# A change to a kernel

A Trainium2 kernel in raw Bass. Each change is traced through the code before it is run; then its result is given, and at the end why.

## The inputs

From the reference program:

~~~python
kernel_name = 'mk_early_fusion_embed_d1_tok_img768_r4_80bb74'
~~~

The reference program's inputs, by name, type and shape:

~~~text
x: float32 [32, 3, 96, 96]
x_txt: int32 [32, 32]
L0_tok_W: float32 [192, 3840]
L0_tok_b: float32 [192]
L0_tok_gamma: float32 [192]
L0_tok_beta: float32 [192]
L0_txt_weight: float32 [50257, 192]
L0_attn_qkv_w: float32 [576, 192]
L0_attn_qkv_b: float32 [576]
L0_attn_proj_w: float32 [192, 192]
L0_attn_proj_b: float32 [192]
L0_ffn_f_know: float32 [128, 192, 128]
L0_ffn_r_know: float32 [128, 128, 192]
L0_ffn_W_fk: float32 [192, 64]
L0_ffn_b_fk: float32 [64]
L0_ffn_W_rk: float32 [192, 64]
L0_ffn_b_rk: float32 [64]
L0_ffn_emb_fk: float32 [128, 64]
L0_ffn_emb_rk: float32 [128, 64]
~~~

## The kernel

This version passes the check below. Parts that the changes do not touch are left out, as marked.

~~~python
from contextlib import ExitStack
import numpy as np
import concourse.bass as bass
from concourse import mybir
F32 = mybir.dt.float32
BF16 = mybir.dt.bfloat16
I32 = mybir.dt.int32
U32 = mybir.dt.uint32
U16 = mybir.dt.uint16
ALU = mybir.AluOpType
ACT = mybir.ActivationFunctionType
AX = mybir.AxisListType
BATCH, CHANNELS, IMAGE, PATCH = 32, 3, 96, 16
D = 192
HALF = D // 2
# ... lines 16 to 19 left out
S = NPATCH + NTEXT
T = BATCH * S
QUADS = BATCH // 4
BLOCK_F = 8 * 8 * CHANNELS
HEADS, HD, TOPK = 12, 16, 32
HH = HEADS // 2
ROWS = HH * S // 4
# ... lines 27 to 32 left out
P = 128
NT = T // P
SPILL = T * K4 // P
# ... lines 36 to 42 left out
PT = HEADS * (HD + 1)
# ... lines 44 to 47 left out
GROUP = 4
# ... lines 49 to 56 left out
def build(nc, a_x, l_x, text_ids, w_shift_a, w_shift_l, w_mid_a, w_mid_l, tok_vec, tok_bias, vocab,
          w_qkv, qk_bias, row_vec, w_proj, f_know, r_know, w_route, route_bias, emb, out):
    ctx = ExitStack()
    with ctx:
        def sb(name, shape, dt=F32):
            return ctx.enter_context(nc.sbuf_tensor(name, shape, dt))
        sem = {}
# ... lines 64 to 67 left out
        h0 = dram("h0", [T, D])
        h1 = dram("h1", [T, D])
# ... lines 70 to 73 left out
        ident = sb("ident", [P, P])
# ... lines 75 to 83 left out
        half_cols = sb("half_cols", [P, 2])
        iota_e = sb("iota_e", [P, NE])
        iota_t = sb("iota_t", [P, max(SPILLS)])
        head_mask = sb("head_mask", [HALF, HH])
        early = sb("early", [P, 38 * D])
        wa = early[:, 0:16 * D].rearrange("p (s d) -> p s d", d=D)
        wl = early[:, 16 * D:24 * D].rearrange("p (s d) -> p s d", d=D)
        wma = early[:, 24 * D:28 * D].rearrange("p (s d) -> p s d", d=D)
        wml = early[:, 28 * D:30 * D].rearrange("p (s d) -> p s d", d=D)
        text = early[:, 30 * D:38 * D].rearrange("p (s d) -> p s d", d=D)
        m_w = early[:, 0:DEPTH * GROUP * 2 * P].rearrange("p (g t f) -> p g t f", g=DEPTH, t=GROUP)
        m_x = early[:, DEPTH * GROUP * 2 * P:DEPTH * GROUP * (2 * P + D)].rearrange("p (g t f) -> p g t f", g=DEPTH, t=GROUP)
# ... lines 96 to 103 stand in the diff
        emb_n = sb("emb_n", [P, 2, DS])
        emb_t = sb("emb_t", [P, 2 * NE])
        shared_from = nc.sbuf_base
        zero = sb("zero", [P, ZERO_W])
        ids = sb("ids", [P, 8], I32)
        xa = sb("xa", [P, 4, HALO, HALO])
        xl = sb("xl", [P, 4, HALO, HALO // 2])
        tokT = sb("tokT", [HALF, 2, 4 * NPATCH])
        tok = sb("tok", [2 * NPATCH, D])
        tok2 = sb("tok2", [2 * NPATCH, D])
        tstat = sb("tstat", [2 * NPATCH, 8])
        tmv = sb("tmv", [2 * NPATCH, 4])
        hb = sb("hb", [S, 2, D])
        hbr = sb("hbr", [S, 2, D])
        hbp = sb("hbp", [S, 2, D])
        stat = sb("stat", [S, 8])
        mv = sb("mv", [S, 6])
# ... lines 121 to 127 stand in the diff
        o = sb("o", [S, D])
        work = sb("work", [ROWS, 2, 8, S])
        tru = sb("tru", [ROWS, 2, 8, S])
        top8 = sb("top8", [ROWS, 8, 8])
        sc1 = sb("sc1", [ROWS, 2, 8, S])
        sc2 = sb("sc2", [ROWS, 8, S])
        smax = sb("smax", [ROWS, 8])
        srec = sb("srec", [S, HEADS])
        pT = sb("pT", [S, 2, HH * S])
        oT = sb("oT", [HALF, 2, S])
        h1b = sb("h1b", [S, 2, D])
# ... lines 139 to 156 left out
        emb_s = sb("emb_s", [P, 2, DS])
        emb_m = sb("emb_m", [P, 8])
# ... lines 159 to 184 left out
        m_halves = m_quarters[:, :, 0:4:3, :]
        m_h = sb("m_h", [P, DEPTH, GROUP, R])
        m_y = sb("m_y", [P, DEPTH, GROUP, D])
        m_yh = m_y[:].rearrange("p g t f -> p (g t f)")[:, 0:DEPTH * GROUP * R].rearrange("p (g t f) -> p g t f", g=DEPTH, t=GROUP)
        bank = [ctx.enter_context(nc.psum_tensor(f"bank{i}", [P, 512], F32)) for i in range(8)]
        turn_bank = [bank[0], bank[1], bank[6], bank[7]]
        ps_pred = bank[0:2]
        ps_true = bank[2:4]
        ps_front, ps_vp, ps_pt, ps_eo = bank[4], bank[5], bank[6], bank[7]
        for name in (
            "consts", "weights_in", "biases_in", "zeroed", "slots_zeroed", "ids_in", "text_in", "text_out",
# ... lines 196 to 202 stand in the diff
            *[f"t_in{d}" for d in range(DEPTH)], "t_stat", "t_aggr", "t_eps", "t_rstd", "t_shift", "t_norm", "t_turn", "t_xt", "t_qmm",
            "t_qd", "t_logit", "t_peak", "t_index", "t_marked", "t_exped", "t_hot", "t_seen", "t_pos", "t_placed",
            "t_weights", "fresh", "base_steps",
            "base_products", "tiles_known",
            "halves_cleared", "slot_steps0", "slot_steps1", "slots_known0", "slots_known1", "sent0", "sent1",
            *[f"got{d}" for d in range(DEPTH)], "sum_steps1", "sum_steps2", "summed1", "summed2",
            *[f"spread{d}" for d in range(DEPTH)], "r_in",
            "res_in0", "res_in1", *[f"out_done{d}" for d in range(DEPTH)], "pool_steps",
            *[f"{n}{d}" for d in range(DEPTH) for n in ("m_in", "h_in", "m_out", "m_over", "m_w")],
            *[f"{n}{r}" for r in range(2) for n in ("m_turn", "m_xt", "m_mm", "m_done")],
        ):
# ... lines 214 to 231 left out
        def runs(b, lo, hi):
            return not is_static(b) or lo <= b <= hi
# ... lines 234 to 267 left out
        def logits_of(i):
            return bank[(2, 5, 6, 7)[i % 4]][:, 0:2 * NE].rearrange("p (r n) -> p r n", r=2)
        h0_pairs = h0.rearrange("(q s) d -> q s d", s=S)
        @block.sync
        def _(sp):
# ... lines 273 to 292 left out
            def load_residual(b, par):
                if runs(b, 2, BATCH):
                    sp.wait_ge(sem["hbp_done"], b - 1)
                sp.dma_start(hbr[:, par, :], h0[bass.ds(b * S, S), :]).then_inc(sem[f"hbr_in{par}"], 16)
            sp.dma_start(tok_row[:], tok_vec).then_inc(sem["biases_in"], 16)
            sp.dma_start(tok_b[:], tok_bias).then_inc(sem["biases_in"], 16)
            sp.dma_start(qkv[:], w_qkv).then_inc(sem["biases_in"], 16)
            sp.dma_start(qk_b[:], qk_bias).then_inc(sem["biases_in"], 16)
            sp.dma_start(row_b[:], row_vec).then_inc(sem["biases_in"], 16)
            sp.dma_start(wp[:], w_proj).then_inc(sem["biases_in"], 16)
            sp.dma_start(w_rt[:], w_route).then_inc(sem["biases_in"], 16)
            sp.dma_start(rt_b[:], route_bias).then_inc(sem["biases_in"], 16)
            sp.dma_start(emb_n[:], emb).then_inc(sem["biases_in"], 16)
# ... lines 306 to 319 left out
            def store_h1(b, par):
                sp.wait_ge(sem["h1_done"], b + 1)
                sp.dma_start(h1[bass.ds(b * S, S), :], h1b[:, par, :]).then_inc(sem[f"h1_out{par}"], 16)
            slots_flat = slots_x.rearrange("(p s) d -> p (s d)", p=P)
            slots_g_flat = [rows.rearrange("(p s) d -> p (s d)", p=P) for rows in slots_g]
# ... lines 325 to 360 left out
            def load_spill(matrices, rows, j, d):
                numbers = nc.values_load_multi_w_load_instructions(
                    tile_e[0:1, bass.ds((j - MAIN) * GROUP, GROUP)], engines=[mybir.EngineType.SP], min_val=0, max_val=NE - 1,
                    skip_runtime_bounds_check_because="tile_e is a count of matrices, cut off at NE - 1")[1]
                for t, e in enumerate(numbers):
                    sp.dma_start(m_w[0:rows, d, t:t + 1, 0:matrices.shape[2]],
# ... lines 367 to 392 left out
            def load_sums(g, n):
# ... lines 394 to 397 left out
                rows = slots_g[g][n * GROUP * P:(n + 1) * GROUP * P, :]
                sp.dma_start(m_h[:, d], rows.rearrange("(p t) d -> p t d", p=P)).then_inc(sem[f"h_in{d}"], 16)
# ... lines 400 to 419 left out
        def _(pool):
            nc.gpsimd.memset(ident[:], 0.0)
# ... lines 422 to 433 left out
            nc.gpsimd.memset(head_mask[:], 1.0).then_inc(sem["c_memset"], 1)
            pool.wait_ge(sem["c_memset"], 1)
            nc.gpsimd.affine_select(out=ident[:], in_=ident[:], compare_op=ALU.not_equal, fill=1.0, base=0,
# ... lines 437 to 442 left out
            nc.gpsimd.affine_select(out=head_mask[:], in_=head_mask[:], compare_op=ALU.is_ge, fill=0.0, base=0,
                                    pattern=[[-HD, HH]], channel_multiplier=1).then_inc(sem["c_select"], 1)
            pool.wait_ge(sem["c_select"], 1)
            nc.gpsimd.affine_select(out=head_mask[:], in_=head_mask[:], compare_op=ALU.is_ge, fill=0.0, base=HD - 1,
                                    pattern=[[HD, HH]], channel_multiplier=-1)
            nc.gpsimd.iota(iota_e[:], pattern=[[1, NE]], base=0, channel_multiplier=0,
                           allow_small_or_imprecise_dtypes=True)
            nc.gpsimd.iota(iota_t[:], pattern=[[1, max(SPILLS)]], base=0, channel_multiplier=0,
                           allow_small_or_imprecise_dtypes=True).then_inc(sem["consts"], 1)
            pool.wait_ge(sem["ids_in"], 16)
            for g in range(8):
                nc.gpsimd.indirect_dma_start(text[:, g, :], None, vocab,
                                             bass.IndirectOffsetOnAxis(ids[:, g:g + 1], 0)).then_inc(sem["text_in"], 16)
            def residual(b, par):
# ... lines 457 to 472 stand in the diff
                nc.gpsimd.tensor_tensor(tmv[:, 2:3], tmv[:, 1:2], eps_col[0:n, :], ALU.add).then_inc(sem["emb_eps"], 1)
                pool.wait_ge(sem["emb_eps"], p + 1)
                nc.gpsimd.tensor_tensor(tmv[:, 3:4], tmv[:, 2:3], minus_half[0:n, :], ALU.pow).then_inc(sem["emb_rstd"], 1)
            def embed_affine(p):
                n = 2 * NPATCH
                pool.wait_ge(sem["emb_norm"], p + 1)
                nc.gpsimd.tensor_tensor(tok[:], tok[:], tok_row[0:n, 0, :], ALU.mult).then_inc(sem["emb_gamma"], 1)
                pool.wait_ge(sem["emb_gamma"], p + 1)
                if runs(p, 1, BATCH):
                    pool.wait_ge(sem["emb_out"], p * 32)
                nc.gpsimd.tensor_tensor(tok2[:], tok[:], tok_row[0:n, 1, :], ALU.add).then_inc(sem["emb_done"], 1)
            def rstd(b):
                n = mv.shape[0]
                pool.wait_ge(sem["ln_aggr"], b + 1)
                nc.gpsimd.tensor_tensor(mv[:, 4:5], mv[:, 0:1], minus_one[0:n, :], ALU.mult)
                nc.gpsimd.tensor_tensor(mv[:, 2:3], mv[:, 1:2], eps_col[0:n, :], ALU.add).then_inc(sem["ln_eps"], 1)
                pool.wait_ge(sem["ln_eps"], b + 1)
                nc.gpsimd.tensor_tensor(mv[:, 3:4], mv[:, 2:3], minus_half[0:n, :], ALU.pow).then_inc(sem["ln_eps2"], 1)
                pool.wait_ge(sem["ln_eps2"], b + 1)
# ... lines 492 to 502 stand in the diff
            def slot(b, m):
                par = m % 2
                if runs(b, 1, BATCH):
                    pool.wait_ge(sem["gap_done"], b)
                    if runs(b, 3, BATCH):
                        pool.wait_ge(sem["pt_mm"], 2 * b - 4)
                    nc.gpsimd.tensor_tensor(sc1[:, 1 - par], work[:, 1 - par], tru[:, 1 - par], ALU.add).then_inc(sem["masked"], 1)
                if runs(b, 0, BATCH - 2):
                    spread(b + 1, 1 - par)
                if runs(b, 1, BATCH):
                    pool.wait_ge(sem["smax_done"], b)
                    if runs(b, 2, BATCH):
# ... lines 515 to 520 stand in the diff
                    residual(b - 1, 1 - par)
                if par == 1 and runs(b, 0, BATCH - 5):
                    embed_rstd(pair(b, m, 2))
                    embed_affine(pair(b, m, 2))
            slots_of(pool, slot)
            def t_rstd(i):
                mv2 = t_mv[:, i % 2, :]
                pool.wait_ge(sem["t_aggr"], i + 1)
                if i >= 2:
                    pool.wait_ge(sem["t_norm"], i - 1)
                nc.gpsimd.tensor_tensor(mv2[:, 1:2], mv2[:, 1:2], eps_col[:], ALU.add).then_inc(sem["t_eps"], 1)
                pool.wait_ge(sem["t_eps"], i + 1)
                nc.gpsimd.tensor_tensor(mv2[:, 2:3], mv2[:, 1:2], minus_half[:], ALU.pow).then_inc(sem["t_rstd"], 1)
                pool.wait_ge(sem["t_rstd"], i + 1)
                nc.gpsimd.tensor_scalar(mv2[:, 3:4], mv2[:, 0:1], mv2[:, 2:3], -1.0, ALU.mult, ALU.mult).then_inc(sem["t_shift"], 1)
            def t_one_hot(i):
                if i >= 2:
                    pool.wait_ge(sem["t_pos"], i - 1)
                if i >= 1:
                    pool.wait_ge(sem["t_hot"], i)
                    if i == PARTS[1][0]:
                        nc.gpsimd.tensor_tensor(seen_before[:], t_seen[:, (i - 1) % 2, 1], t_hot[:, (i - 1) % 3, 1], ALU.add)
                        nc.gpsimd.memset(t_seen[:, i % 2, 1], 0.0)
                        nc.gpsimd.tensor_tensor(t_seen[:, i % 2, 0], t_seen[:, (i - 1) % 2, 0], t_hot[:, (i - 1) % 3, 0], ALU.add).then_inc(sem["t_seen"], 1)
                    else:
                        nc.gpsimd.tensor_tensor(t_seen[:, i % 2], t_seen[:, (i - 1) % 2], t_hot[:, (i - 1) % 3], ALU.add).then_inc(sem["t_seen"], 1)
# ... lines 547 to 556 left out
            nc.gpsimd.tensor_tensor(t_seen[:, NT % 2], t_seen[:, (NT - 1) % 2], t_hot[:, (NT - 1) % 3], ALU.add).then_inc(sem["t_seen"], 1)
# ... lines 558 to 600 left out
        def _(act):
            def copy_xt(b, par):
                act.wait_ge(sem["xt_mm"], b + 1)
                if runs(b, 2, BATCH):
                    act.wait_ge(sem["v_mm"], b - 1)
                nc.scalar.activation(xnT[:, par], ps_front[0:HALF, 0:2 * S].rearrange("p (c s) -> p c s", c=2),
                                     ACT.Copy).then_inc(sem["xt_copied"], 1)
            def embed_bias(p):
                act.wait_ge(sem["emb_mm"], p + 1)
                if runs(p, 1, QUADS):
                    act.wait_ge(sem["emb_turned"], 2 * p)
                for e in range(2):
                    last = nc.scalar.activation(tokT[:, e, :], ps_eo[0:HALF, e * 4 * NPATCH:(e + 1) * 4 * NPATCH],
                                                ACT.Identity, bias=tok_b[:, e:e + 1])
                last.then_inc(sem["emb_bias"], 1)
            def embed_copy(p):
# ... lines 617 to 622 stand in the diff
                    last = nc.scalar.activation(qk[:, par, o, :], ps_front[0:HALF, (2 + o) * S:(3 + o) * S],
                                                ACT.Identity, bias=qk_b[:, o:o + 1])
                last.then_inc(sem["qk_copied"], 1)
            def copy_scores(b, par):
                if runs(b, 2, BATCH):
                    act.wait_ge(sem["masked"], b - 1)
                act.wait_ge(sem["score_mm"], b + 1)
                for g in range(2):
                    nc.scalar.activation(work[:, par, 4 * g:4 * g + 4, :],
                                         ps_pred[g][0:ROWS, 0:4 * S].rearrange("p (c s) -> p c s", c=4), ACT.Copy)
                for g in range(2):
                    last = nc.scalar.activation(tru[:, par, 4 * g:4 * g + 4, :],
                                                ps_true[g][0:ROWS, 0:4 * S].rearrange("p (c s) -> p c s", c=4), ACT.Copy)
                last.then_inc(sem["score_copied"], 1)
# ... lines 637 to 641 left out
            act.wait_ge(sem["biases_in"], 16 * 9)
# ... lines 643 to 646 left out
            copy_xt(0, 0)
            copy_qk(0, 0)
            embed_copy(1)
            copy_scores(0, 0)
            scale(1, 1)
            def copy_pt(b, g):
                act.wait_ge(sem["pt_mm"], b * 2 + g + 1)
                if g == 0 and runs(b, 1, BATCH):
                    act.wait_ge(sem["o_mm"], b)
                nc.scalar.activation(pT[:, g, :], ps_pt[0:S, 0:HH * S], ACT.Copy).then_inc(sem["pt_copied"], 1)
            def slot(b, m):
# ... lines 658 to 663 stand in the diff
                    copy_xt(b + 1, 1 - par)
                if runs(b, 1, BATCH):
                    act.wait_ge(sem["topk"], b * 16)
                    nc.scalar.activation(work[:, 1 - par], work[:, 1 - par], ACT.Identity, bias=gap_col[0:ROWS, :], scale=-GAP).then_inc(sem["gap_done"], 1)
                if attended:
                    copy_pt(b - 2, 1)
                if front:
                    copy_qk(b + 1, 1 - par)
                if runs(b, 1, BATCH):
                    act.wait_ge(sem["shifted"], b)
                    nc.scalar.activation(sc1[:, 1 - par], sc2[:], ACT.Exp, scale=SCALE).then_inc(sem["exp_done"], 1)
                if par == 1 and runs(b, 0, BATCH - 5):
                    embed_copy(pair(b, m, 2))
                if attended:
                    act.wait_ge(sem["ot_mm"], b - 1)
                    if runs(b, 3, BATCH + 1):
                        act.wait_ge(sem["proj_mm"], b - 2)
                    nc.scalar.activation(oT[:], ps_front[0:HALF, 0:2 * S].rearrange("p (c s) -> p c s", c=2),
                                         ACT.Copy).then_inc(sem["ot_copied"], 1)
# ... lines 683 to 694 left out
            def t_turned(i):
# ... lines 696 to 698 left out
                nc.scalar.activation(t_xT[:], bank[0][0:HALF, 0:2 * P].rearrange("p (c s) -> p c s", c=2), ACT.Copy).then_inc(sem["t_xt"], 1)
            def t_query(i):
# ... lines 701 to 703 left out
                nc.scalar.activation(t_q[:], bank[1][:, 0:P], ACT.Identity, bias=rt_b[:, 0:1]).then_inc(sem["t_qd"], 1)
# ... lines 705 to 712 left out
            def t_placed(i):
                act.wait_ge(sem["t_pos"], i + 1)
                nc.scalar.activation(place[:, i], bank[3 + i % 2][:, 0:2 * NE].rearrange("p (r n) -> p r n", r=2), ACT.Copy).then_inc(sem["t_placed"], 1)
# ... lines 716 to 729 left out
            def keep_first(j, d):
                if not is_static(j) or j >= DEPTH:
                    act.wait_ge(sem[f"m_out{d}"], own_d(j - DEPTH, d, 16))
                for t in range(GROUP):
                    act.wait_ge(sem["m_mm0"], j * GROUP + t + 1)
                    nc.scalar.activation(m_yh[:, d, t, :], bank[2 + t][:, 0:R], ACT.Copy).then_inc(sem["m_done0"], 1)
# ... lines 736 to 747 left out
            def keep_second(g, j):
# ... lines 749 to 751 left out
                for t in range(GROUP):
                    act.wait_ge(sem["m_mm1"], j * GROUP + t + 1)
                    nc.scalar.activation(m_y[:, d, t, :], bank[2 + t][:, 0:D], ACT.Copy).then_inc(sem["m_done1"], 1)
# ... lines 755 to 761 left out
        def _(pe):
# ... lines 763 to 779 left out
            def embed_turn(p, q, second):
# ... lines 781 to 783 left out
                for e in range(2):
                    last = nc.tensor.transpose(ps_vp[0:2 * NPATCH, D + e * HALF:D + (e + 1) * HALF],
                                               tokT[:, e, second * 2 * NPATCH:(second + 1) * 2 * NPATCH], ident[0:HALF, 0:HALF])
                last.then_inc(sem["emb_turned"], 1)
            def turn_norm(b):
                pe.wait_ge(sem["ln_done"], b + 1)
                if runs(b, 1, BATCH):
                    pe.wait_ge(sem["qk_copied"], b)
                if runs(b, 4, BATCH):
                    pe.wait_ge(sem["ot_copied"], b - 3)
                for c in range(2):
                    last = nc.tensor.transpose(ps_front[0:HALF, c * S:(c + 1) * S], xn[:, c * HALF:(c + 1) * HALF],
                                               ident[0:S, 0:S])
# ... lines 797 to 805 left out
            def values(b, par):
                if runs(b, 1, BATCH):
                    pe.wait_ge(sem["v_done"], b)
                if runs(b, 3, BATCH):
                    pe.wait_ge(sem["h1_done"], b - 2)
                for c in range(2):
                    last = nc.tensor.matmul(ps_vp[0:S, 0:D], xnT[:, par, c, :], qkv[:, c, 2 * D:3 * D],
                                            start=(c == 0), stop=(c == 1))
                last.then_inc(sem["v_mm"], 1)
            def scores(b, par):
                pe.wait_ge(sem["eqbd_done"], b + 1)
                if runs(b, 1, BATCH):
                    pe.wait_ge(sem["score_copied"], b)
# ... lines 819 to 825 stand in the diff
                last.then_inc(sem["score_mm"], 1)
            def turn_probs(b, par, g):
                if g == 0:
                    pe.wait_ge(sem["exp_done"], b + 1)
                    if runs(b, 1, BATCH):
                        pe.wait_ge(sem["o_done"], b)
                else:
                    pe.wait_ge(sem["pt_copied"], 2 * b + 1)
                for c in range(4):
                    last = nc.tensor.transpose(ps_pt[0:S, c * ROWS:(c + 1) * ROWS], sc1[:, par, 4 * g + c, :],
                                               ident[0:ROWS, 0:ROWS])
                last.then_inc(sem["pt_mm"], 1)
            def attend(b, par):
                pe.wait_ge(sem["pt_copied"], 2 * b + 2)
                pe.wait_ge(sem["v_done"], b + 1)
                for g in range(2):
                    for h in range(HH):
                        head = HH * g + h
                        last = nc.tensor.matmul(ps_pt[0:S, head * (HD + 1):(head + 1) * (HD + 1)], pT[:, g, h * S:(h + 1) * S],
                                                v[:, par, head, :], start=True, stop=True)
                last.then_inc(sem["o_mm"], 1)
            def turn_out(b):
                pe.wait_ge(sem["o_done"], b + 1)
                pe.wait_ge(sem["qk_copied"], b + 4 if runs(b, 0, BATCH - 4) else BATCH)
                for c in range(2):
                    last = nc.tensor.transpose(ps_front[0:HALF, c * S:(c + 1) * S], o[:, c * HALF:(c + 1) * HALF],
                                               ident[0:S, 0:S])
                last.then_inc(sem["ot_mm"], 1)
            def project_out(b, m):
                pe.wait_ge(sem["ot_copied"], b + 1)
                if m % 2 == 1 and runs(b, 0, BATCH - 7):
                    pe.wait_ge(sem["emb_copied"], pair(b, m, 4))
                if is_static(b) and b >= BATCH - 2:
                    pe.wait_ge(sem["v_done"], BATCH)
                    pe.wait_ge(sem["h1_done"], b)
                for g in range(2):
                    last = nc.tensor.matmul(ps_vp[0:S, D:2 * D], oT[:, g, :], wp[:, g, :], start=(g == 0), stop=(g == 1))
                last.then_inc(sem["proj_mm"], 1)
            pe.wait_ge(sem["consts"], 1)
            pe.wait_ge(sem["w_sum"], 1)
            for k in range(4):
# ... lines 867 to 873 stand in the diff
            turn_norm(0)
            queries_keys(0, 0)
            embed_turn(1, 0, 1)
            embed(1, 1)
            scores(0, 0)
            embed(1, 2)
            def slot(b, m):
                par = m % 2
                front = runs(b, 0, BATCH - 2)
                attended = runs(b, 2, BATCH + 1)
                if attended:
# ... lines 885 to 906 left out
            def t_turn(i):
# ... lines 908 to 910 left out
                for c in range(2):
                    last = nc.tensor.transpose(bank[0][0:HALF, c * P:(c + 1) * P], xn_all[:, i, c * HALF:(c + 1) * HALF], ident[:])
                last.then_inc(sem["t_turn"], 1)
            def t_query(i):
# ... lines 915 to 917 left out
                for c in range(2):
                    last = nc.tensor.matmul(bank[1][:, 0:P], w_rt[:, c, :], t_xT[:, c, :], start=(c == 0), stop=(c == 1))
# ... lines 920 to 926 left out
            def t_position(i):
                at = bank[3 + i % 2][:, 0:2 * NE]
# ... lines 929 to 932 left out
                if i == NT:
                    nc.tensor.matmul(bank[3 + NT % 2][:, 2 * NE:3 * NE], ones_b[:], seen_before[:], start=True, stop=True)
# ... lines 935 to 954 left out
            for q, part in enumerate((0, 2, 1)):
                last = nc.tensor.transpose(bank[0][:, q * P:(q + 1) * P], count[:, part, :], ident[:])
            last.then_inc(sem["base_products"], 1)
            pe.wait_ge(sem["base_steps"], 7)
            for q in range(3):
                last = nc.tensor.matmul(bank[1][:, q * NE:(q + 1) * NE], ntile_b[:, q, :], upper_f[:], start=True, stop=True)
            last.then_inc(sem["base_products"], 1)
            nc.tensor.matmul(bank[6][:, 0:3], upper_in[:], ntile[:], start=True, stop=True).then_inc(sem["base_products"], 1)
            pe.wait_ge(sem["base_steps"], 13)
            nc.tensor.matmul(bank[3][:, 0:sum(SPILLS)], ones_f[:], ended[:], start=True, stop=True).then_inc(sem["base_products"], 1)
            def turn_first(j, d, t, spill):
# ... lines 966 to 973 left out
                for c in range(2):
                    last = nc.tensor.transpose(turn_bank[t][0:HALF, c * P:(c + 1) * P], m_x[:, d, t, c:D:2], ident[:])
                last.then_inc(sem["m_turn0"], 1)
            def multiply_first(j, d, t):
# ... lines 978 to 980 left out
                for c in range(2):
                    last = nc.tensor.matmul(bank[2 + t][:, 0:R], m_xT[0:HALF, t, c * P:(c + 1) * P],
# ... lines 983 to 995 left out
            def turn_second(j, t):
# ... lines 997 to 1001 left out
                nc.tensor.transpose(turn_bank[t][:, 0:P], m_h[:, d, t, :], ident[:]).then_inc(sem["m_turn1"], 1)
            def multiply_second(j, t, matrices, spill):
# ... lines 1004 to 1006 left out
                for h, matrix in enumerate(matrices):
                    if spill:
                        last = nc.tensor.matmul(bank[2 + t][:, 0:D], m_xT[:, t, h * P:(h + 1) * P], matrix, start=(h == 0), stop=(h == 1))
                    else:
                        last = nc.tensor.matmul(bank[2 + t][h * HALVED:(h + 1) * HALVED, 0:D], m_halves[:, t, h, :], matrix, start=True, stop=True)
# ... lines 1012 to 1023 left out
            for g in range(2):
                for t in range(AHEAD):
                    turn_second(FIRST_GROUP[g], t)
                for jj in range(PART_GROUPS[g]):
                    if jj < PART_MAIN:
                        matrices = [r_all[:, jj * 2 * GROUP + e, :] for e in range(2 * GROUP)]
                    else:
                        at = SPILL_AT[1 + g] + (jj - PART_MAIN) * 2 * GROUP
                        numbers = nc.values_load_multi_w_load_instructions(
                            tile_e[0:1, at:at + 2 * GROUP], engines=[mybir.EngineType.PE], min_val=0, max_val=NE - 1,
                            skip_runtime_bounds_check_because="tile_e is a count of matrices, cut off at NE - 1")[1]
# ... lines 1035 to 1037 left out
        def _(dve):
# ... lines 1039 to 1044 left out
                plain()
                nc.vector.bn_aggr(tmv[:, 0:2], tstat[:, 0:6]).then_inc(sem["emb_aggr"], 1)
            def embed_scale(p):
                dve.wait_ge(sem["emb_rstd"], p + 1)
                nc.vector.tensor_scalar(tok[:], tok[:], tmv[:, 0:1], tmv[:, 3:4], ALU.subtract, ALU.mult).then_inc(sem["emb_norm"], 1)
            def norm(b, par):
                dve.wait_ge(sem[f"hb_in{par}"], own16(b, par))
                nc.vector.bn_stats(stat[:, 0:6], hb[:, par, :]).then_inc(sem["ln_stat"], 1)
                dve.wait_ge(sem["ln_stat"], b + 1)
                plain()
                nc.vector.bn_aggr(mv[:, 0:2], stat[:, 0:6]).then_inc(sem["ln_aggr"], 1)
            def quantise(b, par):
# ... lines 1057 to 1075 stand in the diff
                    if r > 0 or runs(b, 1, BATCH):
                        dve.wait_ge(sem["topk"], base - 1 + half)
                        plain()
                    for c in range(4 * half, 4 * half + 4):
                        last = nc.vector.max(top8[:, c, :], work[:, par, c, :])
                    last.then_inc(sem["topk"], 1)
                for half in range(2):
                    dve.wait_ge(sem["topk"], base + 1 + half)
                    plain()
                    for c in range(4 * half, 4 * half + 4):
                        last = nc.vector.match_replace(work[:, par, c, :], top8[:, c, :], work[:, par, c, :], TAKEN)
                    last.then_inc(sem["topk"], 1)
            def finish(b, par):
                dve.wait_ge(sem["proj_mm"], b + 1)
                dve.wait_ge(sem["hbp_done"], b + 1)
                if runs(b, 2, BATCH):
                    dve.wait_ge(sem[f"h1_out{par}"], own16(b - 2, par))
                nc.vector.tensor_tensor(h1b[:, par, :], ps_vp[0:S, D:2 * D], hbp[:, par, :], ALU.add).then_inc(sem["h1_done"], 1)
# ... lines 1094 to 1097 left out
            for a in range(2):
                nc.vector.tensor_tensor(wa[:, 5 + 4 * a:7 + 4 * a, :], wa[:, 5 + 4 * a:7 + 4 * a, :], wma[:, 2 * a:2 * a + 2, :], ALU.add)
                nc.vector.tensor_tensor(wl[64:P, 2 + 2 * a, :], wl[64:P, 2 + 2 * a, :], wml[64:P, a, :], ALU.add)
                last = nc.vector.tensor_tensor(wl[0:64, 3 + 2 * a, :], wl[0:64, 3 + 2 * a, :], wml[0:64, a, :], ALU.add)
            last.then_inc(sem["w_sum"], 1)
            dve.wait_ge(sem["biases_in"], 16 * 9)
            nc.vector.memset(emb_t[:], 0.0).then_inc(sem["fresh"], 1)
            nc.vector.memset(count[:], 0.0).then_inc(sem["fresh"], 1)
            nc.vector.tensor_tensor(emb_s[:], emb_n[:], emb_n[:], ALU.mult).then_inc(sem["emb_steps"], 1)
            dve.wait_ge(sem["emb_steps"], 1)
            nc.vector.tensor_reduce(emb_m[:, 0:2], emb_s[:], AX.X, ALU.add).then_inc(sem["emb_ss"], 1)
            dve.wait_ge(sem["emb_root"], 1)
            nc.vector.tensor_scalar(emb_m[:, 4:6], emb_m[:, 2:4], 1e-8, None, ALU.add).then_inc(sem["emb_steps"], 1)
            dve.wait_ge(sem["emb_steps"], 2)
# ... lines 1112 to 1121 stand in the diff
            embed_scale(0)
            norm(0, 0)
            quantise(0, 0)
            embed_norm(1)
            embed_scale(1)
            norm(1, 1)
            def slot(b, m):
                par = m % 2
                take = runs(b, 0, BATCH - 1)
                front = runs(b, 0, BATCH - 2)
                back = runs(b, 1, BATCH)
                attended = runs(b, 2, BATCH + 1)
# ... lines 1134 to 1141 stand in the diff
                    take8(b, par, 0)
                if back:
                    dve.wait_ge(sem["masked"], b)
                    nc.vector.tensor_reduce(smax[:], sc1[:, 1 - par], AX.X, ALU.max).then_inc(sem["smax_done"], 1)
                if take:
                    take8(b, par, 1)
                if attended:
                    attended_v = ps_pt[0:S, 0:PT].rearrange("p (h c) -> p h c", h=HEADS)
                    dve.wait_ge(sem["o_mm"], b - 1)
                    nc.vector.reciprocal(srec[:], attended_v[:, :, HD]).then_inc(sem["srec_done"], 1)
                if front:
                    quantise(b + 1, 1 - par)
                if attended:
# ... lines 1155 to 1157 left out
                    nc.vector.tensor_tensor(o[:].rearrange("p (h c) -> p h c", h=HEADS), attended_v[:, :, 0:HD],
                                            srec[:].unsqueeze(2).to_broadcast([S, HEADS, HD]), ALU.mult).then_inc(sem["o_done"], 1)
# ... lines 1160 to 1187 left out
            def t_indices(i):
                dve.wait_ge(sem["t_peak"], i + 1)
                nc.vector.tensor_scalar(t_nm[:, i, :], top[:, i, :, 0], -1.0, None, ALU.mult)
# ... lines 1191 to 1216 left out
            steps.done(nc.vector.tensor_copy(count[:], bank[3 + NT % 2][:, 0:3 * NE].rearrange("p (r n) -> p r n", r=3)))
            nc.vector.tensor_copy(idf[:], idx[:, :, :, 0:K4])
            nc.vector.tensor_tensor(e_all[:], top[:, :, :, 0:K4], top[:, :, :, 0:1].to_broadcast([P, NT, 2, K4]), ALU.subtract).then_inc(sem["t_weights"], 1)
            dve.wait_ge(sem["base_products"], 1)
            totals = bank[0][:, 0:3 * P:P]
            steps.done(nc.vector.tensor_scalar(ntile_i[:, 0:1], totals[:, 0:1], float(P - 1), None, ALU.add))
            steps.done(nc.vector.tensor_scalar(ntile_i[:, 1:3], totals[:, 1:3], float(HALVED - 1), None, ALU.add))
# ... lines 1224 to 1227 left out
            steps.done(nc.vector.tensor_scalar(ntile[:], ntile_i[:, 3:6], -1.0, 0.0, ALU.add, ALU.max))
            steps.wait()
            steps.done(nc.vector.tensor_copy(ntile_b[:], ntile[:].unsqueeze(2).to_broadcast([P, 3, NE])))
            dve.wait_ge(sem["base_products"], 2)
            steps.done(nc.vector.tensor_tensor(base[:], bank[1][:, 0:3 * NE].rearrange("p (r n) -> p r n", r=3),
                                               iota_e[:].unsqueeze(1).to_broadcast([P, 3, NE]), ALU.subtract))
            dve.wait_ge(sem["base_products"], 3)
            nc.vector.tensor_copy(ends[:], bank[6][:, 0:3])
            steps.wait()
            steps.done(nc.vector.tensor_scalar(base[:, 0], base[:, 0], float(P), float(P * (NE - 1)), ALU.mult, ALU.add))
            steps.done(nc.vector.tensor_scalar(base[:, 1:3], base[:, 1:3], float(HALVED), float(HALVED * (NE - 1)), ALU.mult, ALU.add))
# ... lines 1239 to 1242 left out
            steps.done(nc.vector.tensor_scalar(tile_e[:], bank[3][:, 0:sum(SPILLS)], float(NE - 1), None, ALU.min))
# ... lines 1244 to 1246 left out
            def find_slots(r, i):
# ... lines 1248 to 1250 left out
                st.done(nc.vector.scalar_tensor_tensor(s_over[:], place[:, i, r], float(size), base[:, q], ALU.is_ge, ALU.mult))
                st.wait()
                st.done(nc.vector.tensor_tensor(s_at[:], s_over[:], place[:, i, r], ALU.add))
                st.wait()
                for k in range(K4):
                    last = nc.vector.scalar_tensor_tensor(s_hit[:, k, :], iota_e[:], idf[:, i, r, k:k + 1], s_at[:],
                                                          ALU.is_equal, ALU.mult, accum_out=s_f[:, k:k + 1])
                st.done(last)
                st.wait()
                st.done(nc.vector.scalar_tensor_tensor(s_i[:, 0], idf[:, i, r], float(size), s_f[:], ALU.mult, ALU.add))
                st.wait()
                nc.vector.tensor_scalar(s_i[:, 1], s_i[:, 0], P - 1, 2, ALU.bitwise_and, ALU.logical_shift_left)
                nc.vector.tensor_scalar(s_i[:, 2], s_i[:, 0], 7, GROUP - 1, ALU.logical_shift_right, ALU.bitwise_and)
                st.done(nc.vector.tensor_scalar(s_i[:, 3], s_i[:, 0], 9, 9, ALU.logical_shift_right, ALU.logical_shift_left))
                st.wait()
                st.done(nc.vector.tensor_tensor(s_i[:, 1], s_i[:, 1], s_i[:, 2], ALU.add))
                st.wait()
                nc.vector.tensor_tensor(s_all[:, r, i, :], s_i[:, 1], s_i[:, 3], ALU.add).then_inc(sem[f"slots_known{r}"], 1)
# ... lines 1269 to 1272 left out
            nc.vector.tensor_reduce(e_sum[:], e_all[:], AX.X, ALU.add).then_inc(sem["t_weights"], 1)
            dve.wait_ge(sem["t_exped"], NT)
            dve.wait_ge(sem["t_weights"], 3)
            nc.vector.scalar_tensor_tensor(z_all[:], z_all[:], 1e-8, e_sum[:], ALU.mult, ALU.add).then_inc(sem["t_weights"], 1)
# ... lines 1277 to 1279 left out
            nc.vector.tensor_tensor(weights[:], e_all[:], e_sum[:].unsqueeze(3).to_broadcast([P, NT, 2, K4]), ALU.mult).then_inc(sem["t_weights"], 1)
# ... lines 1281 to 1301 left out
            def sum_back(r, i, width):
# ... lines 1303 to 1310 left out
                for k in range(K4):
                    w = weights[:, i, r - 1, k:k + 1]
                    if k == 0:
                        st.done(nc.vector.tensor_scalar(g_sum[:, d, 0:width], g_in[:, d, 0, 0:width], w, None, ALU.mult))
                        continue
                    st.wait()
                    ins = nc.vector.scalar_tensor_tensor(g_sum[:, d, 0:width], g_in[:, d, k, 0:width], w,
                                                         g_sum[:, d, 0:width], ALU.mult, ALU.add)
# ... lines 1319 to 1322 left out
                if r == 2:
                    st.wait()
                    dve.wait_ge(sem[f"res_in{i % 2}"], 16 * (i // 2 + 1))
                    nc.vector.tensor_tensor(g_sum[:, d, :], g_sum[:, d, :], t_h[:, i % 2, :], ALU.add).then_inc(sem["summed2"], 1)
# ... lines 1327 to 1345 left out
_INS = ["a_x", "l_x", "text_ids", "w_shift_a", "w_shift_l", "w_mid_a", "w_mid_l", "tok_vec", "tok_bias", "vocab",
        "w_qkv", "qk_bias", "row_vec", "w_proj", "f_know", "r_know", "w_route", "route_bias", "emb"]
def lay_out(x, x_txt, L0_tok_W, L0_tok_b, L0_tok_gamma, L0_tok_beta, L0_txt_weight, L0_attn_qkv_w,
            L0_attn_qkv_b, L0_attn_proj_w, L0_attn_proj_b, L0_ffn_f_know, L0_ffn_r_know, L0_ffn_W_fk,
            L0_ffn_b_fk, L0_ffn_W_rk, L0_ffn_b_rk, L0_ffn_emb_fk, L0_ffn_emb_rk):
    n8 = IMAGE // 8
    blocks = x.reshape(BATCH, CHANNELS, n8, 8, n8, 8).transpose(3, 5, 1, 0, 2, 4).reshape(BLOCK_F, BATCH, n8, n8)
    ring = [(i - 1) % n8 for i in range(HALO)]
    blocks = blocks[:, :, ring][:, :, :, ring]
    quads = blocks.reshape(BLOCK_F, QUADS, 4, HALO, HALO).transpose(1, 0, 2, 3, 4)
    a_x = quads[:, :P]
    l_x = np.concatenate([quads[:, P:, :, :, 0::2], quads[:, P:, :, :, 1::2]], axis=1)
    w = L0_tok_W.reshape(D, 5, 2, 8, 2, 8, CHANNELS).transpose(1, 2, 4, 3, 5, 6, 0).reshape(5, 2, 2, BLOCK_F, D)
    shifted = np.zeros((4, 4, BLOCK_F, D), w.dtype)
    for s, (ra, ca) in enumerate([(2, 2), (2, 0), (0, 2), (0, 0)]):
        shifted[ra:ra + 2, ca:ca + 2] = w[s + 1]
    w_shift_a = shifted[:, :, :P].reshape(16, P, D).transpose(1, 0, 2)
    w_shift_l = shifted[:, :, P:].reshape(8, P, D).transpose(1, 0, 2)
    w_mid_a = w[0][:, :, :P].reshape(4, P, D).transpose(1, 0, 2)
    w_mid_l = np.concatenate([w[0][:, 1, P:], w[0][:, 0, P:]], axis=1).transpose(1, 0, 2)
    rows = lambda *v: np.broadcast_to(np.stack(v)[None], (P, len(v), D))
    split = lambda m: m.reshape(2, HALF, -1).transpose(1, 0, 2)
    return {
# ... lines 1369 to 1376 stand in the diff
        "emb": np.stack([L0_ffn_emb_fk, L0_ffn_emb_rk], axis=1),
    }
def kernel(**inputs):
    import concourse.bacc as _bacc
    from concourse import mybir as _mybir
    from concourse.bass_utils import run_bass_kernel_spmd as _run
    laid = lay_out(**{k: np.asarray(v) for k, v in inputs.items()})
    nc = _bacc.Bacc("TRN2", target_bir_lowering=False, num_devices=1)
    arrays, args = {}, []
    for name in _INS:
        a = np.ascontiguousarray(laid[name])
        arrays[f"in_{name}"] = a
# ... lines 1389 to 1393 left out
~~~

## The check

Each version is built for the chip and then run in the instruction-level simulator with its race detector on. The run must end, and the outputs must be finite and agree with the reference within bounds. A version can fail by a data race, a semaphore race, a deadlock, NaN or inf, wrong values, a read of memory that it has not written, or a refusal by the build. The simulator fills memory that was never written with NaN and refuses most reads of bytes that still belong to an earlier tile.

## Change 1, to the kernel above

~~~diff
--- before.py
+++ after.py
@@ -96,8 +96,9 @@
         tok_row = sb("tok_row", [P, 2, D])
         tok_b = sb("tok_b", [HALF, 2])
         qkv = sb("qkv", [HALF, 2, 3 * D])
-        qk_b = sb("qk_b", [HALF, 4])
-        row_b = sb("row_b", [P, 2, D])
+        qk_b = sb("qk_b", [HALF, 6])
+        vb = sb("vb", [HALF, 2, S])
+        row_b = sb("row_b", [P, D])
         wp = sb("wp", [HALF, 2, D])
         w_rt = sb("w_rt", [HALF, 2, P])
         rt_b = sb("rt_b", [P, 1])
@@ -121,7 +122,7 @@
         xn = sb("xn", [S, D])
         xnT = sb("xnT", [HALF, 2, 2, S])
         qk = sb("qk", [HALF, 2, 4, S])
-        ek = sb("ek", [HALF, 2, S], BF16)
+        eqk = sb("eqk", [HALF, 4, S], BF16)
         qbd = sb("qbd", [HALF, 2, HH, S])
         eqbd = sb("eqbd", [HALF, 2, HH, S], BF16)
         v = sb("v", [S, 2, HEADS, HD + 1])
@@ -196,7 +197,7 @@
             "c_memset", "c_select", "w_sum",
             "x_in", "emb_mm", "emb_turned", "emb_copied", "emb_bias", "emb_stat", "emb_aggr", "emb_rstd", "emb_eps", "ln_eps", "ln_eps2", "emb_norm", "emb_gamma", "emb_done", "emb_out",
             "hb_in0", "hb_in1", "hbr_in0", "hbr_in1", "ln_stat", "ln_aggr", "ln_rstd", "ln_done", "hbp_done", "xt_mm", "xt_copied", "qk_mm", "v_mm",
-            "qk_copied", "qbd_done", "eqbd_done", "v_done", "score_mm", "score_copied",
+            "qk_copied", "eqk_done", "eqbd_done", "bias_folded", "v_done", "score_mm", "score_copied",
             "topk", "dve_steps", "gap_done", "masked", "smax_done", "shifted", "exp_done", "srec_done",
             "pt_mm", "pt_copied", "o_mm", "o_done", "ot_mm", "ot_copied", "proj_mm", "h1_done", "h1_out0", "h1_out1",
             "emb_steps", "emb_ss", "emb_root", "emb_scaled", "emb_flip", "emb_ready",
@@ -457,16 +458,22 @@
                 pool.wait_ge(sem[f"hbr_in{par}"], own16(b, par))
                 if runs(b, 2, BATCH):
                     pool.wait_ge(sem["h1_done"], b - 1)
-                nc.gpsimd.tensor_tensor(hbp[:, par, :], hbr[:, par, :], row_b[0:S, 1, :], ALU.add).then_inc(sem["hbp_done"], 1)
+                nc.gpsimd.tensor_tensor(hbp[:, par, :], hbr[:, par, :], row_b[0:S, :], ALU.add).then_inc(sem["hbp_done"], 1)
             def spread(b, par):
                 pool.wait_ge(sem["qk_copied"], b + 1)
                 if runs(b, 1, BATCH):
                     pool.wait_ge(sem["score_mm"], b)
                 for g in range(2):
-                    last = nc.gpsimd.tensor_tensor(
+                    nc.gpsimd.tensor_tensor(
                         qbd[:, g], qk[:, par, g, :].unsqueeze(1).to_broadcast([HALF, HH, S]),
                         head_mask[:].unsqueeze(2).to_broadcast([HALF, HH, S]), ALU.mult)
-                last.then_inc(sem["qbd_done"], 1)
+            def spread_quantised(b):
+                pool.wait_ge(sem["eqk_done"], b + 1)
+                for g in range(2):
+                    last = nc.gpsimd.tensor_tensor(
+                        eqbd[:, g], eqk[:, g, :].unsqueeze(1).to_broadcast([HALF, HH, S]),
+                        head_mask[:].unsqueeze(2).to_broadcast([HALF, HH, S]), ALU.mult)
+                last.then_inc(sem["eqbd_done"], 1)
             def embed_rstd(p):
                 n = 2 * NPATCH
                 pool.wait_ge(sem["emb_aggr"], p + 1)
@@ -492,11 +499,12 @@
                 nc.gpsimd.tensor_tensor(mv[:, 5:6], mv[:, 4:5], mv[:, 3:4], ALU.mult).then_inc(sem["ln_rstd"], 1)
             pool.wait_ge(sem["emb_ss"], 1)
             nc.gpsimd.tensor_tensor(emb_m[:, 2:4], emb_m[:, 0:2], half_cols[:], ALU.pow).then_inc(sem["emb_root"], 1)
-            pool.wait_ge(sem["biases_in"], 16 * 9)
+            pool.wait_ge(sem["bias_folded"], 1)
             embed_rstd(0)
             embed_affine(0)
             rstd(0)
             spread(0, 0)
+            spread_quantised(0)
             embed_rstd(1)
             embed_affine(1)
             rstd(1)
@@ -515,6 +523,8 @@
                         pool.wait_ge(sem["exp_done"], b - 1)
                     nc.gpsimd.tensor_tensor(sc2[:], sc1[:, 1 - par], smax[:].unsqueeze(2).to_broadcast([ROWS, 8, S]),
                                             ALU.subtract).then_inc(sem["shifted"], 1)
+                if runs(b, 0, BATCH - 2):
+                    spread_quantised(b + 1)
                 if runs(b, 0, BATCH - 3):
                     rstd(b + 2)
                 if runs(b, 1, BATCH):
@@ -617,6 +627,13 @@
                 act.wait_ge(sem["emb_turned"], p + 1)
                 act.wait_ge(sem["emb_done"], p)
                 nc.scalar.activation(tok[:], ps_vp[0:2 * NPATCH, D:2 * D], ACT.Copy).then_inc(sem["emb_copied"], 1)
+            def copy_v(b, par):
+                act.wait_ge(sem["v_mm"], b + 1)
+                if runs(b, 2, BATCH):
+                    act.wait_ge(sem["o_mm"], b - 1)
+                    act.wait_ge(sem["h1_done"], b - 1)
+                nc.scalar.activation(v[:, par, :, 0:HD], ps_vp[0:S, 0:D].rearrange("p (h c) -> p h c", h=HEADS),
+                                     ACT.Copy).then_inc(sem["v_done"], 1)
             def copy_qk(b, par):
                 act.wait_ge(sem["qk_mm"], b + 1)
                 for o in range(4):
@@ -658,6 +675,8 @@
                 par = m % 2
                 front = runs(b, 0, BATCH - 2)
                 attended = runs(b, 2, BATCH + 1)
+                if runs(b, 1, BATCH):
+                    copy_v(b - 1, 1 - par)
                 if attended:
                     copy_pt(b - 2, 0)
                 if front:
@@ -819,7 +838,7 @@
                 for bank2, lhs in ((ps_pred, eqbd), (ps_true, qbd)):
                     for g in range(2):
                         flat = lhs[:, g].rearrange("p h s -> p (h s)")
-                        rhs = ek[:, g, :] if lhs is eqbd else qk[:, par, 2 + g, :]
+                        rhs = eqk[:, 2 + g, :] if lhs is eqbd else qk[:, par, 2 + g, :]
                         for c in range(4):
                             last = nc.tensor.matmul(bank2[g][0:ROWS, c * S:(c + 1) * S], flat[:, c * ROWS:(c + 1) * ROWS],
                                                     rhs, start=True, stop=True)
@@ -867,7 +886,10 @@
                 embed(0, k)
             pe.wait_ge(sem["biases_in"], 16 * 9)
             pe.wait_ge(sem["emb_scaled"], 1)
-            nc.tensor.transpose(bank[5][:, 0:P], emb_s[:].rearrange("p r d -> p (r d)"), ident[:]).then_inc(sem["emb_flip"], 1)
+            nc.tensor.transpose(bank[5][:, 0:P], emb_s[:].rearrange("p r d -> p (r d)"), ident[:])
+            for c in range(2):
+                last = nc.tensor.matmul(bank[5][0:S, D:2 * D], vb[:, c, :], wp[:, c, :], start=(c == 0), stop=(c == 1))
+            last.then_inc(sem["emb_flip"], 1)
             pe.wait_ge(sem["emb_ready"], 1)
             embed_turn(0, 0, 0)
             embed(1, 0)
@@ -1057,19 +1079,8 @@
                 dve.wait_ge(sem["qk_copied"], b + 1)
                 if runs(b, 1, BATCH):
                     dve.wait_ge(sem["score_mm"], b)
-                nc.vector.tensor_scalar(ek[:].bitcast(U16), qk[:, par, 2:4, :].bitcast(U16)[:, :, 1::2], 0xFF80, None,
-                                        ALU.bitwise_and)
-                dve.wait_ge(sem["qbd_done"], b + 1)
-                nc.vector.tensor_scalar(eqbd[:].rearrange("p g h s -> p (g h s)").bitcast(U16),
-                                        qbd[:].rearrange("p g h s -> p (g h s)").bitcast(U16)[:, 1::2], 0xFF80, None,
-                                        ALU.bitwise_and).then_inc(sem["eqbd_done"], 1)
-            def add_bias_v(b, par):
-                dve.wait_ge(sem["v_mm"], b + 1)
-                if runs(b, 2, BATCH):
-                    dve.wait_ge(sem["o_mm"], b - 1)
-                    dve.wait_ge(sem["proj_mm"], b - 1)
-                nc.vector.tensor_tensor(v[:, par, :, 0:HD], ps_vp[0:S, 0:D].rearrange("p (h c) -> p h c", h=HEADS),
-                                        row_b[0:S, 0, :].rearrange("p (h c) -> p h c", h=HEADS), ALU.add).then_inc(sem["v_done"], 1)
+                nc.vector.tensor_scalar(eqk[:].bitcast(U16), qk[:, par].bitcast(U16)[:, :, 1::2], 0xFF80, None,
+                                        ALU.bitwise_and).then_inc(sem["eqk_done"], 1)
             def take8(b, par, r):
                 base = 16 * b + 4 * r
                 for half in range(2):
@@ -1112,10 +1123,11 @@
             nc.vector.reciprocal(emb_m[:, 6:8], emb_m[:, 4:6]).then_inc(sem["emb_steps"], 1)
             dve.wait_ge(sem["emb_steps"], 3)
             for r in range(2):
-                last = nc.vector.tensor_scalar(emb_s[:, r, :], emb_n[:, r, :], emb_m[:, 6 + r:7 + r], None, ALU.mult)
-            last.then_inc(sem["emb_scaled"], 1)
+                nc.vector.tensor_scalar(emb_s[:, r, :], emb_n[:, r, :], emb_m[:, 6 + r:7 + r], None, ALU.mult)
+            nc.vector.tensor_copy(vb[:], qk_b[:, 4:6].unsqueeze(2).to_broadcast([HALF, 2, S])).then_inc(sem["emb_scaled"], 1)
             dve.wait_ge(sem["emb_flip"], 1)
             dve.wait_ge(sem["fresh"], 2)
+            nc.vector.tensor_tensor(row_b[0:S, :], row_b[0:S, :], bank[5][0:S, D:2 * D], ALU.add).then_inc(sem["bias_folded"], 1)
             nc.vector.tensor_copy(emb_t[0:DS, 0:NE], bank[5][0:DS, 0:P])
             nc.vector.tensor_copy(emb_t[DS:P, NE:2 * NE], bank[5][DS:P, 0:P]).then_inc(sem["emb_ready"], 1)
             embed_norm(0)
@@ -1134,8 +1146,6 @@
                 embeds = par == 1 and runs(b, 0, BATCH - 5)
                 if runs(b, 3, BATCH + 1):
                     finish(b - 3, 1 - par)
-                if back:
-                    add_bias_v(b - 1, 1 - par)
                 if take:
                     dve.wait_ge(sem["score_copied"], b + 1)
                     plain()
@@ -1369,8 +1379,8 @@
         "a_x": a_x, "l_x": l_x, "text_ids": x_txt.astype(np.int32).reshape(8, P).T,
         "w_shift_a": w_shift_a, "w_shift_l": w_shift_l, "w_mid_a": w_mid_a, "w_mid_l": w_mid_l,
         "tok_vec": rows(L0_tok_gamma, L0_tok_beta), "tok_bias": L0_tok_b.reshape(2, HALF).T, "vocab": L0_txt_weight,
-        "w_qkv": split(L0_attn_qkv_w.T), "qk_bias": L0_attn_qkv_b[:2 * D].reshape(4, HALF).T,
-        "row_vec": rows(L0_attn_qkv_b[2 * D:], L0_attn_proj_b), "w_proj": split(L0_attn_proj_w.T),
+        "w_qkv": split(L0_attn_qkv_w.T), "qk_bias": L0_attn_qkv_b.reshape(6, HALF).T,
+        "row_vec": np.broadcast_to(L0_attn_proj_b, (P, D)), "w_proj": split(L0_attn_proj_w.T),
         "f_know": L0_ffn_f_know.reshape(NE, HALF, 2 * R).transpose(1, 0, 2), "r_know": L0_ffn_r_know.transpose(1, 0, 2),
         "w_route": split(np.concatenate([L0_ffn_W_fk, L0_ffn_W_rk], axis=1)),
         "route_bias": np.concatenate([L0_ffn_b_fk, L0_ffn_b_rk])[:, None],
~~~

### Trace

1. The diff, in order.
 - `qk_b` widens to [96,6]; `vb` [96,2,S] is new; `row_b` becomes [128,192].
 - `ek` becomes `eqk` [96,4,S] BF16.
 - Semaphores: `qbd_done` goes; `eqk_done` and `bias_folded` come.
 - Pool: `residual` reads `row_b[0:S, :]`; `spread` loses its increment; `spread_quantised` writes `eqbd` from `eqk`. The `biases_in` wait becomes `bias_folded`. Calls are added in the prologue and in the slot.
 - ACT: `copy_v` reads `ps_vp` (bank 5), writes `v`, and opens the slots from b = 1 to BATCH.
 - PE: `scores` reads `eqk[:, 2 + g, :]`; the flip gains two matmuls into `bank[5][0:S, D:2D]`.
 - DVE: `quantise` is one instruction; `add_bias_v` is gone; `vb` copy and `row_b` add are new.
 - Host: `qk_bias` reshapes to (6, HALF).T; `row_vec` is `L0_attn_proj_b` broadcast.

2. Values of the fold. Columns 4 and 5 of `qk_b` hold v bias entries 0..95 and 96..191. `vb[:, c, :]` repeats column 4+c over S. The product with `wp[:, c, :]`, summed over c, puts bv·Wp in each of S rows. Attention divides by column HD of `attended_v`, the sum of the weights, so a v bias passes through with weight 1. Adding bv·Wp to the projection bias is therefore equivalent.

3. Who writes `vb`, `wp`, `qk_b` before the matmul? DVE passes `biases_in` at 144 before copying `qk_b` into `vb`, and the copy carries `emb_scaled`. The `emb_s` writes precede it on DVE's strict FIFO. PE waits for `biases_in` 144 and `emb_scaled` 1. That covers all operands.

4. Does `start` of the new matmul harm the transpose already in bank 5? The transpose fills columns 0..127 and the matmul columns 192..383. The Trainium skill's PSUM page says that a first matmul clears bits over bank and quadrants, not data. The transpose is not accumulated on afterwards, and the two matmuls are one group, c = 0 then c = 1. `emb_flip` sits on the last, and matmuls complete in order.

5. `row_b` add: DVE waits `emb_flip`, with one PSUM input and one SBUF input, fp32 to SBUF. The PE write that follows, `embed_turn(0, 0, 0)`, waits `emb_ready`, which a later DVE copy raises. `residual` on Pool runs after `bias_folded`.

6. Could the replaced Pool wait lose `tok_row`? `bias_folded` comes after DVE's own wait for `biases_in` 144, so the loads are implied. Could it deadlock? The chain is Pool `emb_root` (issued before the wait), DVE `emb_scaled`, PE `emb_flip`, DVE `bias_folded`. PE's earlier `consts` and DVE's `w_sum` are upstream. No link needs Pool after the wait.

7. Quantising before masking. 0xFF80 keeps sign and exponent in the high half-word; a factor 0 or 1 then gives the same result as masking first, up to the sign of zero. The source view [96,4,136][1::2] is [96,4,68], equal to `eqk`. Pool reads SBUF only.

8. `eqk` reuse. `quantise(b)` waits `score_mm` b, so `scores(b-1)` has read the k half. That `scores` waited `eqbd_done` b, so Pool has read the q half. `eqbd` reuse: `spread_quantised(b)` waits `eqk_done` b+1, raised after the same `score_mm` b. For b = 0 no earlier reader exists; for b = 31 the counts are `eqk_done` 32 and `eqbd_done` 32.

9. Is `qbd` finished when PE starts, now that `qbd_done` is gone? PE waits only `eqbd_done` b+1. Each Q7 core takes Pool instructions in FIFO order, and completion needs all eight cores, so the later `eqbd` instruction cannot complete before the `qbd` ones. `qk[:, par]` is rewritten two iterations later, by `copy_qk` behind `qk_mm`; PE issues that after `scores(b-2)`, whose wait implies both Pool reads and the DVE read.

10. Can the mid-slot Pool wait stall for ever? In slot b Pool waits `eqk_done` b+2. DVE reaches `quantise(b+1)` after `masked` b and `smax_done` b, both served by Pool earlier in the slot, and `o_mm` b-1, served by PE and ACT. `qk_copied` b+2 comes from ACT slot b, which before `copy_qk` needs nothing Pool does after this point. In the prologue, `quantise(0, 0)` stands before `embed_norm(1)`, so Pool's later `embed_rstd(1)` is not required.

11. Bank 5 now has ACT reading v while DVE `finish` reads columns D:2D. Can they meet? In slot b, `copy_v(b-1)` waits `h1_done` b-2, so `finish(b-3)` is done (slot 3: `h1_done` 1, `finish(0)`). The following one, `finish(b-2)`, needs `project_out(b-2)`, which waits `ot_copied` b-1. ACT raises that later in slot b, after `copy_v(b-1)`. Slots 1 and 2 have no earlier `finish`. At the end, `project_out(30)` waits `v_done` 32.

12. PE against `copy_v`. `values(b)` waits `v_done` b. `project_out(b-2)` is behind `ot_copied`, as above. `project_out(b-3)` is done, because `h1_done` b-2 follows it. The waits of `embed_turn` are left out; a guard by `v_done` or by later ACT progress would still hold.

13. `v` reuse: `copy_v(b')` waits `o_mm` b'-1, so `attend(b'-2)` has read that parity.

14. Does `copy_v` first in ACT's slot create a cycle? It needs `v_mm` b. `copy_xt(b+1)` in the same slot already waits `v_mm` b, but after `copy_pt(b-2, 0)`. The PE slot body is left out. `values(b)` waiting `h1_done` b-2 fits `values(b)` in slot b, so `values(b-1)` lies in slot b-1. `o_mm` b-2 needs `copy_pt(b-3, 1)` and `h1_done` b-2 needs `ot_copied` b-2, both from ACT slot b-1.

15. Weighing. Nothing printed fails. The riskiest new access is ACT's read of bank 5 beside DVE's `finish`; `act.wait_ge(sem["h1_done"], b - 1)` closes one side and `ot_copied` the other. The remaining doubt is the unprinted PE slot and `embed_turn` waits. The version is expected to pass.

Verdict before the run: it passes the check (chance of passing: 83 in 100).

### Result

The version passed the check. It also gave the right result on a Trainium2 chip.

## Why change 1 passed

A near version failed with a data race:

~~~text
PsumBankConflict: PSUM bank conflict (core 0): DVE READ(bank5) and the earlier Activation READ(bank5) both use PSUM bank 5, partitions 0-31, and nothing orders them: the earlier instruction is Activation instruction #58 and engine DVE is only synchronized with Activation instructions through #52.
Prior Instruction I-2931 : ACT Activation wait:S[proj_mm]>=1 out=[dt.float32@v_set:[[408, 68], [17, 12], [1, 16]]] in=[dt.float32@bank5_set:[[512, 68], [1, 192]], 0, 1, 0] func=ActivationFunctionType.Copy  update:S[v_done]++1
[cut]
~~~

From that version to this one:

~~~diff
--- before.py
+++ after.py
@@ -632,5 +632,5 @@
                 if runs(b, 2, BATCH):
                     act.wait_ge(sem["o_mm"], b - 1)
-                    act.wait_ge(sem["proj_mm"], b - 1)
+                    act.wait_ge(sem["h1_done"], b - 1)
                 nc.scalar.activation(v[:, par, :, 0:HD], ps_vp[0:S, 0:D].rearrange("p (h c) -> p h c", h=HEADS),
                                      ACT.Copy).then_inc(sem["v_done"], 1)
~~~

The riskiest move is taking the v copy out of DVE. In the passing kernel `add_bias_v` and `finish` both read bank 5 on DVE, so one queue kept them apart and `proj_mm` only had to order them against PE. With `copy_v` on ACT, `proj_mm` releases both engines: `finish(0)` waits `proj_mm` 1, and so did the near version's `copy_v(2)`, shown as `wait:S[proj_mm]>=1`. The message reports a DVE READ and an Activation READ of bank5, unordered. The DVE side is likely `finish`, whose instruction is cut from the message.

The Trainium skill's PSUM page decides it: ScalarE and VectorE reads in one bank and quadrant collide, disjoint columns included. So columns 0..191 against 192..383 do not help.

`act.wait_ge(sem["h1_done"], b - 1)` orders one side: `copy_v(2)` starts after `finish(0)` has completed. The other side holds because `finish(1)` needs `project_out(1)`, which waits `ot_copied` 2. ACT raises that in slot 3, after `copy_v(2)` at the head of the same slot. For the last items `project_out(30)` waits `v_done` 32. Both the simulator and the chip accepted this version; no chip run of the near version is shown.

The trace in hindsight. The forecast was right. Step 11 decided it, with both directions: `h1_done` 1 for `finish(0)` in slot 3, and `ot_copied` for the following `finish`.

Step 10 is false in part: "`masked` b and `smax_done` b, both served by Pool". DVE waits only `masked` b there; its own `tensor_reduce` raises `smax_done`, and Pool waits for it. The absence of a cycle still follows.

Step 9 on the rewrite of `qk` and step 14 on the PE slot rested on left-out lines, as did step 12 on `embed_turn`. The pass settles these for the simulator's checks, and the chip run gave the right result.

To carry over. When a PSUM read moves from one engine to another, list every other reader of that bank and check both orders between the two engines. A PE semaphore that both readers wait on does not order them, and disjoint columns do not separate them.
